# Dropping waits on PE, ACT and DVE that look implied by other waits, and folding the down-weight load and output-store semaphores into one

A Trainium2 kernel in raw Bass, reviewed for correctness before it was run.

## The reference

~~~python
import numpy as np
import jax
import jax.numpy as jnp
def _softmax(x, axis=-1):
    return jax.nn.softmax(x, axis=axis)
def _gelu(x):
    return jax.nn.gelu(x, approximate=True)
def _silu(x):
    return jax.nn.silu(x)
def _sigmoid(x):
    return jax.nn.sigmoid(x)
def _layernorm(x, axis=-1, eps=1e-05):
    m = jnp.mean(x, axis=axis, keepdims=True)
    v = jnp.var(x, axis=axis, keepdims=True)
    return (x - m) / jnp.sqrt(v + eps)
def _scatter_add(tgt, idx, src, axis=0):
    return tgt.at[idx].add(src)
def _segment_sum(src, seg, n):
    return jax.ops.segment_sum(src, seg, n)
kernel_name = 'mk_seq_preln_d1_jaxref_r8_da3bb0'
def setup_inputs(seed: int=0):
    np.random.seed(seed)
    _w = jnp.asarray
    def _L0_attn_setup():
        import jax, jax.numpy as jnp
        import numpy as np
        D_MODEL = 128
        NUM_HEADS = 16
        OMEGA_0 = 30.0
        D_K = D_MODEL // NUM_HEADS
        def _siren_uniform(key, shape, fan_in, omega_0=OMEGA_0):
            bound = np.sqrt(6.0 / fan_in) / omega_0
            return jax.random.uniform(key, shape, minval=-bound, maxval=bound, dtype=jnp.float32)
        key = jax.random.key(seed)
        ks = jax.random.split(key, 9)
        B, S = (2, 256)
        x = jax.random.normal(ks[0], (B, S, D_MODEL), dtype=jnp.float32)
        Wq = _siren_uniform(ks[1], (D_MODEL, D_MODEL), D_MODEL)
        bq = _siren_uniform(ks[2], (D_MODEL,), D_MODEL)
        Wk = _siren_uniform(ks[3], (D_MODEL, D_MODEL), D_MODEL)
        bk = _siren_uniform(ks[4], (D_MODEL,), D_MODEL)
        Wv = _siren_uniform(ks[5], (D_MODEL, D_MODEL), D_MODEL)
        bv = _siren_uniform(ks[6], (D_MODEL,), D_MODEL)
        Wo = _siren_uniform(ks[7], (D_MODEL, D_MODEL), D_MODEL)
        bo = _siren_uniform(ks[8], (D_MODEL,), D_MODEL)
        return {'x': x, 'Wq': Wq, 'bq': bq, 'Wk': Wk, 'bk': bk, 'Wv': Wv, 'bv': bv, 'Wo': Wo, 'bo': bo}
    _L0_attn_in = _L0_attn_setup()
    def _L0_ffn_setup():
        import jax, jax.numpy as jnp
        import numpy as np
        B, S, H, I, E_ROUTED, TOP_K = (8, 256, 128, 256, 8, 2)
        def _expert(x, Wg, Wu, Wd):
            return jax.nn.silu(x @ Wg.T) * (x @ Wu.T) @ Wd.T
        key = jax.random.key(seed)
        ks = jax.random.split(key, 9)
        s = 0.02
        return {'x': jax.random.normal(ks[0], (B, S, H), dtype=jnp.float32), 'Wg_s': jax.random.normal(ks[1], (I, H), dtype=jnp.float32) * s, 'Wu_s': jax.random.normal(ks[2], (I, H), dtype=jnp.float32) * s, 'Wd_s': jax.random.normal(ks[3], (H, I), dtype=jnp.float32) * s, 'Wg': jax.random.normal(ks[4], (E_ROUTED, I, H), dtype=jnp.float32) * s, 'Wu': jax.random.normal(ks[5], (E_ROUTED, I, H), dtype=jnp.float32) * s, 'Wd': jax.random.normal(ks[6], (E_ROUTED, H, I), dtype=jnp.float32) * s, 'Wr': jax.random.normal(ks[7], (E_ROUTED, H), dtype=jnp.float32) * s, 'rb': jnp.zeros((E_ROUTED,), dtype=jnp.float32)}
    _L0_ffn_in = _L0_ffn_setup()
    _d = {'L0_attn_x': _L0_attn_in['x'], 'L0_attn_Wq': _L0_attn_in['Wq'], 'L0_attn_bq': _L0_attn_in['bq'], 'L0_attn_Wk': _L0_attn_in['Wk'], 'L0_attn_bk': _L0_attn_in['bk'], 'L0_attn_Wv': _L0_attn_in['Wv'], 'L0_attn_bv': _L0_attn_in['bv'], 'L0_attn_Wo': _L0_attn_in['Wo'], 'L0_attn_bo': _L0_attn_in['bo'], 'L0_ffn_Wg_s': _L0_ffn_in['Wg_s'], 'L0_ffn_Wu_s': _L0_ffn_in['Wu_s'], 'L0_ffn_Wd_s': _L0_ffn_in['Wd_s'], 'L0_ffn_Wg': _L0_ffn_in['Wg'], 'L0_ffn_Wu': _L0_ffn_in['Wu'], 'L0_ffn_Wd': _L0_ffn_in['Wd'], 'L0_ffn_Wr': _L0_ffn_in['Wr'], 'L0_ffn_rb': _L0_ffn_in['rb']}
    _x0 = _d['L0_attn_x']
    _d['L0_attn_x'] = jax.random.normal(jax.random.fold_in(jax.random.key(seed), 1), (8, 512, 128), dtype=_x0.dtype)
    del _x0
    return _d
def reference(L0_attn_x, L0_attn_Wq, L0_attn_bq, L0_attn_Wk, L0_attn_bk, L0_attn_Wv, L0_attn_bv, L0_attn_Wo, L0_attn_bo, L0_ffn_Wg_s, L0_ffn_Wu_s, L0_ffn_Wd_s, L0_ffn_Wg, L0_ffn_Wu, L0_ffn_Wd, L0_ffn_Wr, L0_ffn_rb):
    def _L0_attn_ref(x, Wq, bq, Wk, bk, Wv, bv, Wo, bo):
        import jax, jax.numpy as jnp
        import numpy as np
        D_MODEL = 128
        NUM_HEADS = 16
        OMEGA_0 = 30.0
        D_K = D_MODEL // NUM_HEADS
        def _siren_uniform(key, shape, fan_in, omega_0=OMEGA_0):
            bound = np.sqrt(6.0 / fan_in) / omega_0
            return jax.random.uniform(key, shape, minval=-bound, maxval=bound, dtype=jnp.float32)
        B, S, _ = x.shape
        scale = np.sqrt(D_K).astype(np.float32)
        def proj(W, b):
            y = jnp.einsum('bsd,ed->bse', x, W) + b
            return y.reshape(B, S, NUM_HEADS, D_K).transpose(0, 2, 1, 3)
        Q = proj(Wq, bq)
        K = proj(Wk, bk)
        V = proj(Wv, bv)
        logits = jnp.einsum('bhqd,bhkd->bhqk', Q, K) / scale
        attn = jnp.sin(OMEGA_0 * logits)
        out = jnp.einsum('bhqk,bhkd->bhqd', attn, V)
        out = out.transpose(0, 2, 1, 3).reshape(B, S, D_MODEL)
        return jnp.einsum('bsd,ed->bse', out, Wo) + bo
    def _L0_ffn_ref(x, Wg_s, Wu_s, Wd_s, Wg, Wu, Wd, Wr, rb):
        import jax, jax.numpy as jnp
        import numpy as np
        B, S, H, I, E_ROUTED, TOP_K = (8, 256, 128, 256, 8, 2)
        def _expert(x, Wg, Wu, Wd):
            return jax.nn.silu(x @ Wg.T) * (x @ Wu.T) @ Wd.T
        shared = _expert(x, Wg_s, Wu_s, Wd_s)
        logits = jnp.einsum('bsh,eh->bse', x, Wr) + rb
        probs = jax.nn.sigmoid(logits)
        scores, idx = jax.lax.top_k(probs, TOP_K)
        cw = (jax.nn.one_hot(idx, E_ROUTED, dtype=x.dtype) * scores[..., None]).sum(-2)
        out = shared
        for e in range(E_ROUTED):
            out = out + cw[..., e:e + 1] * _expert(x, Wg[e], Wu[e], Wd[e])
        return out
    x = L0_attn_x
    x = x + _L0_attn_ref(_layernorm(x, axis=-1), L0_attn_Wq, L0_attn_bq, L0_attn_Wk, L0_attn_bk, L0_attn_Wv, L0_attn_bv, L0_attn_Wo, L0_attn_bo)
    x = x + _L0_ffn_ref(_layernorm(x, axis=-1), L0_ffn_Wg_s, L0_ffn_Wu_s, L0_ffn_Wd_s, L0_ffn_Wg, L0_ffn_Wu, L0_ffn_Wd, L0_ffn_Wr, L0_ffn_rb)
    return x
_drawn_inputs = setup_inputs
def setup_inputs(seed=0):
    import zlib
    import numpy as np
    out = dict(_drawn_inputs(seed))
    spreads = {'L0_ffn_rb': (0.0, 0.8)}
    factors = {'L0_attn_Wq': 7.256,
     'L0_attn_bq': 8.0,
     'L0_attn_Wk': 7.384,
     'L0_attn_bk': 8.0,
     'L0_attn_Wv': 7.331,
     'L0_attn_bv': 8.0,
     'L0_attn_Wo': 7.152,
     'L0_attn_bo': 8.0,
     'L0_ffn_Wg_s': 6.649,
     'L0_ffn_Wu_s': 6.455,
     'L0_ffn_Wd_s': 6.399,
     'L0_ffn_Wg': 8.0,
     'L0_ffn_Wu': 8.0,
     'L0_ffn_Wd': 8.0,
     'L0_ffn_Wr': 8.0}
    for name, (base, spread) in spreads.items():
        noise = np.random.default_rng([zlib.crc32(name.encode()), seed]).standard_normal(out[name].shape)
        drawn = base * np.exp(spread * noise) if base else spread * noise
        out[name] = jnp.asarray(drawn.astype(out[name].dtype))
    for name, factor in factors.items():
        out[name] = (out[name] * factor).astype(out[name].dtype)
    return out
~~~

## The kernel before

This version passed the check below.

~~~python
from contextlib import ExitStack
import numpy as np
import concourse.bass as bass
from concourse import mybir
ALU = mybir.AluOpType
ACT = mybir.ActivationFunctionType
F32 = mybir.dt.float32
F16 = mybir.dt.float16
U32 = mybir.dt.uint32
P = 128
ROWS, SEQ, DM = 8, 512, 128
HEADS, DK = 16, 8
GROUPS, PER = 4, 4
TT = SEQ // P
EXP, HID, CH = 9, 256, 2
ROUTED = EXP - 1
PAD = ROUTED + 6
EPS = 1e-5
GRID = 256.0
MAGIC = 1.5 * 2.0 ** 31
KSCALE = 16.0
QSCALE = (GRID / KSCALE) * 30.0 / (np.sqrt(DK) * 2.0 * np.pi)
SIN_SCALE = -float(np.nextafter(np.float32(2.0 * np.pi / GRID), np.float32(0.0)))
XSCALE, WSCALE = 256.0, 64.0
UNSCALE = 1.0 / (XSCALE * WSCALE)
HALVES = 2 * GROUPS * TT
UNITS = HALVES // 2
PIECES = EXP * CH
S_OUT = 2
S_XT2 = 4
S_ROUTE = 5
S_TOP = 6
S_LN1, S_APPLY1 = 0, 1
S_XT1, S_Q, S_K, S_V = 2, 3, 4, 5
S_FFN = 7
def piece_slot(p):
    return S_FFN + (p * (HALVES - 2 - S_FFN)) // (PIECES - 1)
PIECES_AT = [[p for p in range(PIECES) if piece_slot(p) == s] for s in range(HALVES)]
DOWN_AT = [[p for p in range(PIECES) if (piece_slot(p + 1) if p + 1 < PIECES else HALVES - 1) == s]
           for s in range(HALVES)]
def round_on_vector(u):
    return u % 4 == 3
VROUNDS = [sum(round_on_vector(x) for x in range(u)) for u in range(HALVES + 1)]
SROUNDS = [u - VROUNDS[u] for u in range(HALVES + 1)]
def sine_attention_moe_kernel(nc, x, wq, bq, wk, bk, wv, bv, wo, bo, wgu, wd, wr, rb, ident, out):
    with ExitStack() as ctx:
        def sb(name, shape, dt=F32):
            return ctx.enter_context(nc.sbuf_tensor(name, shape, dt))
        def ps(name, shape):
            return ctx.enter_context(nc.psum_tensor(name, shape, F32))
        def sem(name):
            return ctx.enter_context(nc.semaphore(name))
        score = [ps(f"score{i}", [P, 2, SEQ]) for i in range(2)]
        o_ps = ps("o_ps", [P, SEQ])
        g_ps = ps("g_ps", [P, SEQ])
        u_ps = ps("u_ps", [P, SEQ])
        d_ps = ps("d_ps", [P, SEQ])
        x_all = sb("x_all", [P, ROWS * TT * DM])
        keys = [sb(f"keys{i}", [P, HEADS, SEQ], F16) for i in range(2)]
        queries = [sb(f"queries{i}", [P, GROUPS, SEQ], F16) for i in range(2)]
        vals = [sb(f"vals{i}", [P, TT, HEADS * 32]) for i in range(2)]
        phase = [sb(f"phase{i}", [P, 2, SEQ]) for i in range(4)]
        attn = [sb(f"attn{i}", [P, PER, SEQ]) for i in range(2)]
        wgu_f = sb("wgu_f", [P, EXP * 2 * HID])
        wgu_hi = sb("wgu_hi", [P, EXP * 2 * HID], F16)
        wgu_lo = sb("wgu_lo", [P, EXP * 2 * HID], F16)
        wd_s = sb("wd_s", [P, EXP, CH, DM])
        wq_s, wk_s, wv_s, wo_s, id_s = (sb(n, [P, DM]) for n in ("wq_s", "wk_s", "wv_s", "wo_s", "id_s"))
        bv_s, bo_s = sb("bv_s", [P, DM]), sb("bo_s", [P, DM])
        bq_s, bk_s, bqs, bks = (sb(n, [P, 1]) for n in ("bq_s", "bk_s", "bqs", "bks"))
        wr_s, rb_s = sb("wr_s", [P, ROUTED]), sb("rb_s", [P, ROUTED])
        stats = [sb(f"stats{i}", [P, TT, 6]) for i in range(2)]
        mv = [sb(f"mv{i}", [P, TT, 2]) for i in range(2)]
        var_eps = [sb(f"var_eps{i}", [P, TT]) for i in range(2)]
        rstd = [sb(f"rstd{i}", [P, TT]) for i in range(2)]
        xn = [sb(f"xn{i}", [P, TT, DM]) for i in range(2)]
        turn_v, turn_p = sb("turn_v", [P, 1]), sb("turn_p", [P, 1])
        minus_half = sb("minus_half", [P, TT])
        xn_t = sb("xn_t", [P, SEQ])
        qf, kf = sb("qf", [P, SEQ]), sb("kf", [P, SEQ])
        parts = {n: sb(n, [P, SEQ], F16) for n in ("q_hi", "q_lo", "k_hi", "k_lo")}
        o_t = sb("o_t", [P, SEQ])
        x2_t = sb("x2_t", [P, SEQ])
        x2_hi, x2_lo = sb("x2_hi", [P, SEQ], F16), sb("x2_lo", [P, SEQ], F16)
        gate = [sb(f"gate{i}", [P, SEQ]) for i in range(2)]
        hid = [sb(f"hid{i}", [P, SEQ]) for i in range(2)]
        scaled = [sb(f"scaled{i}", [P, TT, DM]) for i in range(2)]
        acc = sb("acc", [P, TT, DM])
        logit, tanh_z = sb("logit", [P, TT, ROUTED]), sb("tanh_z", [P, TT, ROUTED])
        prob, rest = sb("prob", [P, TT, PAD]), sb("rest", [P, TT, PAD])
        top8, wanted = sb("top8", [P, TT, 8]), sb("wanted", [P, TT, 8])
        weight = sb("weight", [P, TT, ROUTED])
        q_dram = nc.dram_tensor("q_parts", (2 * P, SEQ), F16, kind="Internal").ap()
        k_dram = nc.dram_tensor("k_parts", (2 * P, SEQ), F16, kind="Internal").ap()
        ld_x0, ld_x, ld_id, ld_wqk, ld_wv, ld_small, ld_wo, ld_gu, ld_d, ld_r = (
            sem(n) for n in ("ld_x0", "ld_x", "ld_id", "ld_wqk", "ld_wv", "ld_small", "ld_wo", "ld_gu", "ld_d", "ld_r"))
        consts = sem("consts")
        zero_k = sem("zero_k")
        bias_ready = sem("bias_ready")
        weights_split = sem("weights_split")
        split_step = sem("split_step")
        stats_done = [sem(f"stats_done{i}") for i in range(2)]
        mv_done = [sem(f"mv_done{i}") for i in range(2)]
        var_ready = [sem(f"var_ready{i}") for i in range(2)]
        rstd_ready = [sem(f"rstd_ready{i}") for i in range(2)]
        xn_ready = [sem(f"xn_ready{i}") for i in range(2)]
        res_ready = sem("res_ready")
        xt1_done, xt_ready = sem("xt1_done"), sem("xt_ready")
        q_done, k_done, v_done = sem("q_done"), sem("k_done"), sem("v_done")
        qf_ready, kf_ready, v_ready = sem("qf_ready"), sem("kf_ready"), sem("v_ready")
        q_hi_ready, k_hi_ready = sem("q_hi_ready"), sem("k_hi_ready")
        q_split, k_split = sem("q_split"), sem("k_split")
        q_stored, k_stored = sem("q_stored"), sem("k_stored")
        q_loaded, k_loaded = sem("q_loaded"), sem("k_loaded")
        scored = sem("scored")
        rounded_s, rounded_v = sem("rounded_s"), sem("rounded_v")
        reduced = sem("reduced")
        sined = sem("sined")
        summed = sem("summed")
        o_ready, y_done, x1_done = sem("o_ready"), sem("y_done"), sem("x1_done")
        xt2_done, x2_ready, x2_hi_ready, x2_lo_ready = (sem(n) for n in ("xt2_done", "x2_ready", "x2_hi_ready", "x2_lo_ready"))
        r_done, logit_ready, tanh_ready = sem("r_done"), sem("logit_ready"), sem("tanh_ready")
        prob_ready, top_ready, wanted_ready, rest_ready, weight_ready = (
            sem(n) for n in ("prob_ready", "top_ready", "wanted_ready", "rest_ready", "weight_ready"))
        gate_done, up_done, gate_ready, hid_ready, down_done = (
            sem(n) for n in ("gate_done", "up_done", "gate_ready", "hid_ready", "down_done"))
        scaled_ready = sem("scaled_ready")
        acc_added = sem("acc_added")
        stored = sem("stored")
        def x_row(b):
            return x_all[:, bass.ds(b * (TT * DM), TT * DM)]
        def x_tile(b, t):
            return x_all[:, bass.ds(b * (TT * DM) + t * DM, DM)]
        block = ctx.enter_context(nc.Block())
        def held(eng, value):
            return value if isinstance(value, int) else eng.snap(value)
        def steps(eng, prologue, step, epilogue):
            prologue()
            step(0, 0, True, False)
            with eng.Fori(0, (ROWS - 2) // 2) as i:
                step(i * 2 + 1, 1, False, False)
                step(i * 2 + 2, 0, False, False)
            step(ROWS - 1, 1, False, True)
            epilogue()
        @block.sync
        def _(sync):
            x_tiles = x.rearrange("b (t p) d -> p b t d", p=P)
            out_rows = out.rearrange("b (t p) d -> b p t d", p=P)
            sync.dma_start(x_row(0).rearrange("p (t d) -> p t d", t=TT), x_tiles[:, 0]).then_inc(ld_x0, 16)
            sync.dma_start(wq_s[:, :], wq).then_inc(ld_wqk, 16)
            sync.dma_start(wk_s[:, :], wk).then_inc(ld_wqk, 16)
            sync.dma_start(wv_s[:, :], wv).then_inc(ld_wv, 16)
            for b in range(1, ROWS):
                sync.dma_start(x_all[:, b * TT * DM:(b + 1) * TT * DM].rearrange("p (t d) -> p t d", t=TT),
                               x_tiles[:, b]).then_inc(ld_x, 16)
            sync.dma_start(wgu_f[:, :].rearrange("p (e c) -> p e c", e=EXP),
                           wgu.rearrange("e p c -> p e c")).then_inc(ld_gu, 16)
            sync.dma_start(wo_s[:, :], wo).then_inc(ld_wo, 16)
            sync.dma_start(wd_s[:, :, :, :], wd.rearrange("e (c p) n -> p e c n", p=P)).then_inc(ld_d, 16)
            def spread(split_count, stored_count, par, name, split, stored_, loaded, dram):
                sync.wait_ge(split, split_count)
                for part, half in enumerate(("hi", "lo")):
                    sync.dma_start(dram[part * P:(part + 1) * P, :], parts[f"{name}_{half}"][:, :]).then_inc(stored_, 16)
                sync.wait_ge(stored_, stored_count)
                rows = dram.rearrange("(s j a d) t -> s a d j t", s=2, j=GROUPS, a=PER)
                whole = dram.rearrange("(s j r) t -> s r j t", s=2, j=GROUPS)
                for g in range(4):
                    if name == "q":
                        sync.dma_start(queries[par][32 * g:32 * g + 32, :, :], whole[g // 2]).then_inc(loaded, 16)
                    else:
                        for a in range(PER):
                            r = 32 * g + DK * a
                            sync.dma_start(keys[par][r:r + DK, a::PER, :], rows[g % 2, a]).then_inc(loaded, 16)
            def prepare(n, par, first):
                split_count, stored_count = held(sync, n + 1), held(sync, n * 32 + 32)
                spread(split_count, stored_count, par, "q", q_split, q_stored, q_loaded, q_dram)
                if first:
                    sync.wait_ge(zero_k, 1)
                spread(split_count, stored_count, par, "k", k_split, k_stored, k_loaded, k_dram)
            def store(j):
                row, count = held(sync, j), held(sync, j * ROUTED + ROUTED)
                sync.wait_ge(acc_added, count)
                sync.dma_start(out_rows[bass.ds(row, 1)].rearrange("a p t d -> p (a t) d"), acc[:, :, :]).then_inc(stored, 16)
            def prologue():
                prepare(0, 0, True)
            def step(b, par, first, last):
                if not last:
                    if first:
                        sync.wait_ge(consts, 1)
                    prepare(b + 1, 1 - par, first)
                if not first:
                    store(b - 1)
            def epilogue():
                store(ROWS - 1)
                sync.wait_ge(stored, 16 * ROWS)
                sync.wait_ge(q_stored, 32 * ROWS)
                sync.wait_ge(k_stored, 32 * ROWS)
            steps(sync, prologue, step, epilogue)
        @block.tensor
        def _(pe):
            def transposes(n, which, bank):
                pe.wait_ge(xn_ready[which], n + 1)
                for t in range(TT):
                    mm = pe.transpose(bank[:, t * P:(t + 1) * P], xn[which][:, t, :], id_s[:, :])
                return mm
            def xt1(n, first):
                if not first:
                    pe.wait_ge(scaled_ready, (n - 2) * EXP)
                transposes(n, 0, d_ps).then_inc(xt1_done, 1)
            def project_q(n):
                pe.wait_ge(xt_ready, n + 1)
                pe.matmul(d_ps[:, :], wq_s[:, :], xn_t[:, :], start=True, stop=True).then_inc(q_done, 1)
            def project_k(n):
                pe.wait_ge(qf_ready, n + 1)
                pe.matmul(d_ps[:, :], wk_s[:, :], xn_t[:, :], start=True, stop=True).then_inc(k_done, 1)
            def project_v(n):
                pe.wait_ge(kf_ready, n + 1)
                for t in range(TT):
                    mm = pe.matmul(d_ps[:, t * P:(t + 1) * P], xn_t[:, t * P:(t + 1) * P], wv_s[:, :],
                                   start=True, stop=True)
                mm.then_inc(v_done, 1)
            def scores(b, par, u, first):
                j, kt, pair = u // 2 // TT, u // 2 % TT, u % 2
                if u == 0:
                    pe.wait_ge(q_loaded, b * 64 + 64)
                    pe.wait_ge(k_loaded, b * 256 + 256)
                if not (first and u < 2):
                    pe.wait_ge(reduced, b * HALVES + u - 1)
                for i in range(2):
                    mm = pe.matmul(score[u % 2][:, i, :], keys[par][:, j * PER + 2 * pair + i, kt * P:(kt + 1) * P],
                                   queries[par][:, j, :], start=True, stop=True)
                mm.then_inc(scored, 1)
            def sum_values(b, par, k, first):
                j, kt = k // TT, k % TT
                pe.wait_ge(sined, b * HALVES + 2 * k + 2)
                if k == 0:
                    pe.wait_ge(v_ready, b + 1)
                    if not first:
                        pe.wait_ge(o_ready, b)
                for a in range(PER):
                    h = (j * PER + a) * 32
                    mm = pe.matmul(o_ps[32 * a:32 * a + 32, :], vals[par][:, kt, h:h + 32], attn[k % 2][:, a, :],
                                   start=(k == 0), stop=(k == UNITS - 1))
                mm.then_inc(summed, 1)
            def project_out(j):
                pe.wait_ge(o_ready, j + 1)
                pe.wait_ge(gate_ready, j * PIECES)
                for t in range(TT):
                    mm = pe.matmul(g_ps[:, t * P:(t + 1) * P], o_t[:, t * P:(t + 1) * P], wo_s[:, :],
                                   start=True, stop=True)
                mm.then_inc(y_done, 1)
            def xt2(j):
                pe.wait_ge(hid_ready, j * PIECES)
                transposes(j, 1, u_ps).then_inc(xt2_done, 1)
            def route(j):
                pe.wait_ge(x2_ready, j + 1)
                pe.wait_ge(x1_done, j + 1)
                for t in range(TT):
                    mm = pe.matmul(g_ps[:, t * ROUTED:(t + 1) * ROUTED], x2_t[:, t * P:(t + 1) * P], wr_s[:, :],
                                   start=True, stop=True)
                mm.then_inc(r_done, 1)
            def gate_up(j, p):
                e, c = p // CH, p % CH
                if p == 0:
                    pe.wait_ge(x2_lo_ready, j + 1)
                    pe.wait_ge(logit_ready, j + 1)
                for bank, off, free, done in ((g_ps, 0, gate_ready, gate_done), (u_ps, HID, hid_ready, up_done)):
                    if p:
                        pe.wait_ge(free, j * PIECES + p)
                    w = e * 2 * HID + off + c * P
                    pe.matmul(bank[:, :], wgu_hi[:, w:w + P], x2_hi[:, :], start=True, stop=False)
                    pe.matmul(bank[:, :], wgu_hi[:, w:w + P], x2_lo[:, :], start=False, stop=False)
                    pe.matmul(bank[:, :], wgu_lo[:, w:w + P], x2_hi[:, :], start=False, stop=True).then_inc(done, 1)
            def down(j, p, prepared):
                e, c = p // CH, p % CH
                pe.wait_ge(hid_ready, j * PIECES + p + 1)
                if p == 0 and prepared:
                    pe.wait_ge(v_ready, j + 3)
                if c == 0 and e:
                    pe.wait_ge(scaled_ready, j * EXP + e)
                for t in range(TT):
                    mm = pe.matmul(d_ps[:, t * P:(t + 1) * P], hid[p % 2][:, t * P:(t + 1) * P], wd_s[:, e, c, :],
                                   start=(c == 0 and t == 0), stop=(c == CH - 1 and t == TT - 1),
                                   skip_group_check=True)
                mm.then_inc(down_done, 1)
            def prologue():
                pe.wait_ge(ld_id, 16)
                xt1(0, True)
                pe.wait_ge(ld_wqk, 32)
                project_q(0)
                project_k(0)
                pe.wait_ge(ld_wv, 16)
                project_v(0)
            def experts_slot(j, s, prepared):
                for p in PIECES_AT[s]:
                    gate_up(j, p)
                for p in DOWN_AT[s]:
                    down(j, p, prepared)
            def step(b, par, first, last):
                for s in range(HALVES):
                    scores(b, par, s, first)
                    if s == 1 and not first:
                        sum_values(b - 1, 1 - par, UNITS - 1, False)
                    elif s % 2 and s > 1:
                        sum_values(b, par, (s - 3) // 2, first)
                    if s == S_OUT and not first:
                        project_out(b - 1)
                    if s == S_XT2 and not first:
                        xt2(b - 1)
                    if s == S_ROUTE and not first:
                        route(b - 1)
                    if not last:
                        if s == S_XT1:
                            xt1(b + 1, first)
                        if s == S_Q:
                            project_q(b + 1)
                        if s == S_K:
                            project_k(b + 1)
                        if s == S_V:
                            project_v(b + 1)
                    if not first:
                        experts_slot(b - 1, s, not last)
                if first:
                    for q in (ld_wo, ld_d, ld_r):
                        pe.wait_ge(q, 16)
                    pe.wait_ge(weights_split, 1)
            def epilogue():
                j = ROWS - 1
                sum_values(j, 1, UNITS - 1, False)
                project_out(j)
                xt2(j)
                route(j)
                for s in range(S_FFN, HALVES):
                    experts_slot(j, s, False)
            steps(pe, prologue, step, epilogue)
        @block.scalar
        def _(act):
            act.dma_start(id_s[:, :], ident).then_inc(ld_id, 16)
            act.dma_start(bq_s[:, :], bq).then_inc(ld_small, 16)
            act.dma_start(bk_s[:, :], bk).then_inc(ld_small, 16)
            act.dma_start(bv_s[:, :], bv.partition_broadcast(P)).then_inc(ld_small, 16)
            act.dma_start(bo_s[:, :], bo.partition_broadcast(P)).then_inc(ld_small, 16)
            act.dma_start(rb_s[:, :], rb.partition_broadcast(P)).then_inc(ld_small, 16)
            act.dma_start(wr_s[:, :], wr).then_inc(ld_r, 16)
            def copy_xt(n, first):
                act.wait_ge(xt1_done, n + 1)
                if not first:
                    act.wait_ge(v_done, n)
                act.activation(xn_t[:, :], d_ps[:, :], ACT.Copy).then_inc(xt_ready, 1)
            def scale_q(n, first):
                act.wait_ge(q_done, n + 1)
                if not first:
                    act.wait_ge(q_split, n)
                act.activation(qf[:, :], d_ps[:, :], ACT.Identity, bias=bqs[:, 0:1], scale=float(QSCALE)).then_inc(qf_ready, 1)
            def scale_k(n, first):
                act.wait_ge(k_done, n + 1)
                if not first:
                    act.wait_ge(k_split, n)
                act.activation(kf[:, :], d_ps[:, :], ACT.Identity, bias=bks[:, 0:1], scale=KSCALE).then_inc(kf_ready, 1)
            def round_turns(b, u):
                act.wait_ge(scored, b * HALVES + u + 1)
                act.activation(phase[u % 4][:, :, :], score[u % 2][:, :, :], ACT.Copy, bias=MAGIC).then_inc(rounded_s, 1)
            def sine(b, u, first):
                k = u // 2
                act.wait_ge(reduced, b * HALVES + u + 1)
                if not (first and k < 2):
                    act.wait_ge(summed, b * UNITS + k - 1)
                act.activation(attn[k % 2][:, 2 * (u % 2):2 * (u % 2) + 2, :], phase[u % 4][:, :, :], ACT.Sin,
                               scale=SIN_SCALE).then_inc(sined, 1)
            def copy_o(j):
                act.wait_ge(summed, j * UNITS + UNITS)
                act.wait_ge(y_done, j)
                act.activation(o_t[:, :], o_ps[:, :], ACT.Copy).then_inc(o_ready, 1)
            def copy_x2(j):
                act.wait_ge(xt2_done, j + 1)
                act.wait_ge(up_done, j * PIECES)
                act.activation(x2_t[:, :], u_ps[:, :], ACT.Copy, scale=XSCALE).then_inc(x2_ready, 1)
                act.activation(x2_hi[:, :], u_ps[:, :], ACT.Copy, scale=XSCALE).then_inc(x2_hi_ready, 1)
            def tanh_half(j):
                act.wait_ge(logit_ready, j + 1)
                act.activation(tanh_z[:, :, :], logit[:, :, :], ACT.Tanh, scale=0.5).then_inc(tanh_ready, 1)
            def silu(j, p):
                act.wait_ge(gate_done, j * PIECES + p + 1)
                if p >= 2:
                    act.wait_ge(hid_ready, j * PIECES + p - 1)
                act.activation(gate[p % 2][:, :], g_ps[:, :], ACT.Silu, scale=UNSCALE).then_inc(gate_ready, 1)
            def prologue():
                act.preload_act_table(ACT.Silu)
                act.wait_ge(ld_small, 80)
                act.activation(bqs[:, :], bq_s[:, :], ACT.Copy, scale=float(QSCALE)).then_inc(bias_ready, 1)
                act.activation(bks[:, :], bk_s[:, :], ACT.Copy, scale=KSCALE).then_inc(bias_ready, 1)
                act.wait_ge(bias_ready, 2)
                copy_xt(0, True)
                scale_q(0, True)
                scale_k(0, True)
            def step(b, par, first, last):
                for s in range(HALVES):
                    if not round_on_vector(s):
                        round_turns(b, s)
                    if s:
                        sine(b, s - 1, first)
                    elif not first:
                        sine(b - 1, HALVES - 1, False)
                    if s == 1 and not first:
                        copy_o(b - 1)
                    if s == S_XT2 and not first:
                        copy_x2(b - 1)
                    if s == S_TOP and not first:
                        tanh_half(b - 1)
                    if not last:
                        if s == S_XT1:
                            copy_xt(b + 1, False)
                        if s == S_Q:
                            scale_q(b + 1, False)
                        if s == S_K:
                            scale_k(b + 1, False)
                    if not first:
                        for p in PIECES_AT[s]:
                            silu(b - 1, p)
            def epilogue():
                j = ROWS - 1
                sine(j, HALVES - 1, False)
                copy_o(j)
                copy_x2(j)
                tanh_half(j)
                for p in range(PIECES):
                    silu(j, p)
            steps(act, prologue, step, epilogue)
        @block.vector
        def _(dve):
            def turn_after(signal, count):
                dve.wait_ge(signal, count)
                dve.memset(turn_v[:, :], 0.0)
            def norm_stats(n, which):
                for t in range(TT):
                    ins = dve.bn_stats(stats[which][:, t, :], x_tile(n, t))
                ins.then_inc(stats_done[which], 1)
                turn_after(stats_done[which], n + 1)
                for t in range(TT):
                    ins = dve.bn_aggr(mv[which][:, t, :], stats[which][:, t, :])
                ins.then_inc(mv_done[which], 1)
                dve.wait_ge(mv_done[which], n + 1)
                dve.tensor_scalar(var_eps[which][:, :], mv[which][:, :, 1], EPS, None, ALU.add).then_inc(var_ready[which], 1)
            def norm_apply(n, which, first):
                dve.wait_ge(rstd_ready[which], n + 1)
                if not first:
                    dve.wait_ge((xt1_done, xt2_done)[which], n)
                for t in range(TT):
                    ins = dve.tensor_scalar(xn[which][:, t, :], x_tile(n, t), mv[which][:, t, 0:1],
                                            rstd[which][:, t:t + 1], ALU.subtract, ALU.mult)
                ins.then_inc(xn_ready[which], 1)
            def place_v(n, par):
                dve.wait_ge(v_done, n + 1)
                for t in range(TT):
                    src = d_ps[:, t * P:(t + 1) * P].rearrange("p (a j d) -> p a j d", a=PER, j=GROUPS)
                    bias = bv_s[:, :].rearrange("p (a j d) -> p a j d", a=PER, j=GROUPS)
                    base = vals[par][:, t, :]
                    dst = bass.AP(base.tensor, base.offset, [base.ap[0], [32, PER], [PER * 32 + DK, GROUPS], [1, DK]])
                    ins = dve.tensor_tensor(dst, src, bias, ALU.add)
                ins.then_inc(v_ready, 1)
            def round_turns(b, u, first):
                dve.wait_ge(scored, b * HALVES + u + 1)
                if not (first and u < 4):
                    dve.wait_ge(sined, b * HALVES + u - 3)
                dve.tensor_scalar(phase[u % 4][:, :, :], score[u % 2][:, :, :], MAGIC, None, ALU.add).then_inc(rounded_v, 1)
            def reduce_turns(b, u):
                if round_on_vector(u):
                    dve.wait_ge(rounded_v, b * VROUNDS[HALVES] + VROUNDS[u] + 1)
                else:
                    dve.wait_ge(rounded_s, b * SROUNDS[HALVES] + SROUNDS[u] + 1)
                dve.scalar_tensor_tensor(out=phase[u % 4][:, :, :], in0=phase[u % 4][:, :, :], scalar=MAGIC,
                                         in1=score[u % 2][:, :, :], op0=ALU.subtract, op1=ALU.subtract).then_inc(reduced, 1)
            def residual(j):
                dve.wait_ge(y_done, j + 1)
                dve.wait_ge(res_ready, j + 1)
                dve.tensor_tensor(x_row(j), g_ps[:, :], x_row(j), ALU.add).then_inc(x1_done, 1)
                turn_after(x1_done, j + 1)
            def split_x2(j):
                dve.wait_ge(x2_hi_ready, j + 1)
                dve.wait_ge(up_done, j * PIECES)
                dve.tensor_tensor(x2_lo[:, :], x2_t[:, :], x2_hi[:, :], ALU.subtract).then_inc(x2_lo_ready, 1)
            def logits(j):
                dve.wait_ge(r_done, j + 1)
                bias = rb_s[:, :].unsqueeze(1).broadcast_to([P, TT, ROUTED])
                dve.scalar_tensor_tensor(out=logit[:, :, :], in0=g_ps[:, 0:TT * ROUTED].rearrange("p (t e) -> p t e", t=TT),
                                         scalar=1.0 / XSCALE, in1=bias, op0=ALU.mult, op1=ALU.add).then_inc(logit_ready, 1)
            def top_two(j):
                dve.wait_ge(tanh_ready, j + 1)
                dve.tensor_scalar(prob[:, :, 0:ROUTED], tanh_z[:, :, :], 0.5, 0.5, ALU.mult, ALU.add).then_inc(prob_ready, 1)
                turn_after(prob_ready, j + 1)
                for t in range(TT):
                    ins = dve.max(top8[:, t, :], prob[:, t, 0:ROUTED])
                ins.then_inc(top_ready, 1)
                dve.wait_ge(top_ready, j + 1)
                dve.tensor_copy(wanted[:, :, 0:2], top8[:, :, 0:2]).then_inc(wanted_ready, 1)
                turn_after(wanted_ready, j + 1)
                for t in range(TT):
                    ins = dve.match_replace(rest[:, t, :], wanted[:, t, :], prob[:, t, :], 0.0)
                ins.then_inc(rest_ready, 1)
                dve.wait_ge(rest_ready, j + 1)
                dve.tensor_tensor(weight[:, :, :], prob[:, :, 0:ROUTED], rest[:, :, 0:ROUTED], ALU.subtract).then_inc(weight_ready, 1)
            def hidden(j, p):
                dve.wait_ge(up_done, j * PIECES + p + 1)
                dve.wait_ge(gate_ready, j * PIECES + p + 1)
                if p >= 2:
                    dve.wait_ge(down_done, j * PIECES + p - 1)
                dve.scalar_tensor_tensor(out=hid[p % 2][:, :], in0=u_ps[:, :], scalar=UNSCALE, in1=gate[p % 2][:, :],
                                         op0=ALU.mult, op1=ALU.mult).then_inc(hid_ready, 1)
            def weigh(j, e):
                dve.wait_ge(down_done, j * PIECES + CH * (e + 1))
                d = d_ps[:, :].rearrange("p (t n) -> p t n", t=TT)
                if e == 0:
                    dve.wait_ge(stored, j * 16)
                    dve.tensor_tensor(acc[:, :, :].rearrange("p t n -> p (t n)"), d_ps[:, :], x_row(j), ALU.add).then_inc(scaled_ready, 1)
                    return
                if e > 2:
                    dve.wait_ge(acc_added, j * ROUTED + e - 2)
                if e == 1:
                    dve.wait_ge(weight_ready, j + 1)
                w = weight[:, :, e - 1:e].broadcast_to([P, TT, DM])
                dve.tensor_tensor(scaled[e % 2][:, :, :], d, w, ALU.mult).then_inc(scaled_ready, 1)
            def experts_slot(j, s):
                for p in PIECES_AT[s]:
                    hidden(j, p)
                for p in DOWN_AT[s]:
                    if p % CH == CH - 1:
                        weigh(j, p // CH)
            def prologue():
                dve.memset(keys[0][:, :, :].rearrange("p h t -> p (h t)").bitcast(U32), 0).then_inc(zero_k, 1)
                dve.wait_ge(ld_x0, 16)
                norm_stats(0, 0)
                norm_apply(0, 0, True)
                dve.wait_ge(ld_small, 80)
                dve.wait_ge(consts, 1)
                place_v(0, 0)
            def step(b, par, first, last):
                if first:
                    dve.wait_ge(ld_x, 16 * (ROWS - 1))
                for s in range(HALVES):
                    if round_on_vector(s):
                        round_turns(b, s, first)
                    reduce_turns(b, s)
                    if s == S_OUT and not first:
                        residual(b - 1)
                        norm_stats(b - 1, 1)
                    if s == S_XT2 and not first:
                        norm_apply(b - 1, 1, False)
                    if s == S_ROUTE and not first:
                        split_x2(b - 1)
                        logits(b - 1)
                    if s == S_TOP and not first:
                        top_two(b - 1)
                    if not last:
                        if s == S_LN1:
                            norm_stats(b + 1, 0)
                        if s == S_APPLY1:
                            norm_apply(b + 1, 0, False)
                        if s == S_V:
                            place_v(b + 1, 1 - par)
                    if not first:
                        experts_slot(b - 1, s)
            def epilogue():
                j = ROWS - 1
                residual(j)
                norm_stats(j, 1)
                norm_apply(j, 1, False)
                split_x2(j)
                logits(j)
                top_two(j)
                for s in range(S_FFN, HALVES):
                    experts_slot(j, s)
            steps(dve, prologue, step, epilogue)
        @block.gpsimd
        def _(pool):
            def inv_sqrt(n, which):
                pool.wait_ge(var_ready[which], n + 1)
                pool.tensor_tensor(rstd[which][:, :], var_eps[which][:, :], minus_half[:, :], ALU.pow).then_inc(rstd_ready[which], 1)
            def add_bo(n):
                pool.wait_ge(xn_ready[0], n + 1)
                row = x_row(n).rearrange("p (t d) -> p t d", t=TT)
                pool.tensor_tensor(row, row, bo_s[:, :].unsqueeze(1).broadcast_to([P, TT, DM]), ALU.add).then_inc(res_ready, 1)
            def split(n, name, full, ready, hi_ready, done, stored_, first):
                pool.wait_ge(ready, n + 1)
                if not first:
                    pool.wait_ge(stored_, n * 32)
                pool.tensor_tensor(turn_p[:, :], minus_half[:, 0:1], minus_half[:, 0:1], ALU.add)
                pool.tensor_copy(parts[f"{name}_hi"][:, :], full[:, :]).then_inc(hi_ready, 1)
                pool.wait_ge(hi_ready, n + 1)
                pool.tensor_tensor(parts[f"{name}_lo"][:, :], full[:, :], parts[f"{name}_hi"][:, :], ALU.subtract).then_inc(done, 1)
            def prepare(n, first):
                inv_sqrt(n, 0)
                split(n, "q", qf, qf_ready, q_hi_ready, q_split, q_stored, first)
                split(n, "k", kf, kf_ready, k_hi_ready, k_split, k_stored, first)
                add_bo(n)
            def add_experts(j):
                for r in range(ROUTED):
                    pool.wait_ge(scaled_ready, j * EXP + r + 2)
                    if r:
                        pool.wait_ge(acc_added, j * ROUTED + r)
                    pool.tensor_tensor(acc[:, :, :], acc[:, :, :], scaled[(r + 1) % 2][:, :, :], ALU.add).then_inc(acc_added, 1)
            def prologue():
                pool.memset(minus_half[:, :], -0.5)
                pool.memset(wanted[:, :, :], -1.0)
                pool.memset(prob[:, :, :], -1.0)
                pool.memset(vals[0][:, :, :], 0.0)
                pool.memset(vals[1][:, :, :], 0.0)
                pool.memset(keys[1][:, :, :].rearrange("p h t -> p (h t)").bitcast(U32), 0).then_inc(consts, 1)
                pool.wait_ge(consts, 1)
                pool.wait_ge(ld_small, 80)
                prepare(0, True)
                pool.wait_ge(ld_gu, 16)
                pool.tensor_scalar(wgu_f[:, :], wgu_f[:, :], WSCALE, 1.0, ALU.mult, ALU.mult).then_inc(split_step, 1)
                pool.wait_ge(split_step, 1)
                pool.tensor_copy(wgu_hi[:, :], wgu_f[:, :]).then_inc(split_step, 1)
                pool.wait_ge(split_step, 2)
                pool.tensor_tensor(wgu_lo[:, :], wgu_f[:, :], wgu_hi[:, :], ALU.subtract).then_inc(weights_split, 1)
            def step(b, par, first, last):
                if not last:
                    inv_sqrt(b + 1, 0)
                if not first:
                    inv_sqrt(b - 1, 1)
                if not last:
                    split(b + 1, "q", qf, qf_ready, q_hi_ready, q_split, q_stored, False)
                    split(b + 1, "k", kf, kf_ready, k_hi_ready, k_split, k_stored, False)
                    add_bo(b + 1)
                if not first:
                    add_experts(b - 1)
            def epilogue():
                inv_sqrt(ROWS - 1, 1)
                add_experts(ROWS - 1)
            steps(pool, prologue, step, epilogue)
def kernel(L0_attn_x, L0_attn_Wq, L0_attn_bq, L0_attn_Wk, L0_attn_bk, L0_attn_Wv, L0_attn_bv, L0_attn_Wo, L0_attn_bo,
           L0_ffn_Wg_s, L0_ffn_Wu_s, L0_ffn_Wd_s, L0_ffn_Wg, L0_ffn_Wu, L0_ffn_Wd, L0_ffn_Wr, L0_ffn_rb):
    import concourse.bacc as _bacc
    from concourse.bass_utils import run_bass_kernel_spmd as _run
    order = np.arange(DM).reshape(PER, GROUPS, DK).transpose(1, 0, 2).reshape(-1)
    gate = np.concatenate([np.asarray(L0_ffn_Wg_s)[None], np.asarray(L0_ffn_Wg)]).transpose(0, 2, 1)
    up = np.concatenate([np.asarray(L0_ffn_Wu_s)[None], np.asarray(L0_ffn_Wu)]).transpose(0, 2, 1)
    down = np.concatenate([np.asarray(L0_ffn_Wd_s)[None], np.asarray(L0_ffn_Wd)]).transpose(0, 2, 1)
    arrays = {
        "x": np.asarray(L0_attn_x),
        "wq": np.asarray(L0_attn_Wq)[order].T, "bq": np.asarray(L0_attn_bq)[order].reshape(DM, 1),
        "wk": np.asarray(L0_attn_Wk)[order].T, "bk": np.asarray(L0_attn_bk)[order].reshape(DM, 1),
        "wv": np.asarray(L0_attn_Wv).T, "bv": np.asarray(L0_attn_bv),
        "wo": np.asarray(L0_attn_Wo).T, "bo": np.asarray(L0_attn_bo),
        "wgu": np.concatenate([gate, up], axis=2), "wd": down,
        "wr": np.asarray(L0_ffn_Wr).T, "rb": np.asarray(L0_ffn_rb),
        "ident": np.eye(P, dtype=np.float32),
    }
    nc = _bacc.Bacc("TRN2", target_bir_lowering=False, num_devices=1)
    arrays = {f"in_{n}": np.ascontiguousarray(a) for n, a in arrays.items()}
    args = [nc.dram_tensor(n, a.shape, mybir.dt.from_np(a.dtype), kind="ExternalInput").ap() for n, a in arrays.items()]
    out = nc.dram_tensor("out", (ROWS, SEQ, DM), F32, kind="ExternalOutput").ap()
    sine_attention_moe_kernel(nc, *args, out)
    return _run(nc, [arrays], core_ids=[0]).results[0]["out"]
~~~

## The change

The kernel pipelines sine attention for one row against the mixture-of-experts layer of the row before, with hand-written semaphores across five engines. This version removes cross-engine waits whose ordering already follows from another wait on the same engine together with in-order execution. It also replaces `ld_d` and `stored` with one semaphore, `acc_free`: the down-weight load gives the first 16 and each row's output store gives 16 more. The aim is fewer wait instructions in the unrolled slots and one semaphore fewer, with the arithmetic unchanged.

~~~diff
--- before.py
+++ after.py
@@ -91,10 +91,10 @@
         top8, wanted = sb("top8", [P, TT, 8]), sb("wanted", [P, TT, 8])
         weight = sb("weight", [P, TT, ROUTED])
         q_dram = nc.dram_tensor("q_parts", (2 * P, SEQ), F16, kind="Internal").ap()
         k_dram = nc.dram_tensor("k_parts", (2 * P, SEQ), F16, kind="Internal").ap()
-        ld_x0, ld_x, ld_id, ld_wqk, ld_wv, ld_small, ld_wo, ld_gu, ld_d, ld_r = (
-            sem(n) for n in ("ld_x0", "ld_x", "ld_id", "ld_wqk", "ld_wv", "ld_small", "ld_wo", "ld_gu", "ld_d", "ld_r"))
+        ld_x0, ld_x, ld_id, ld_wqk, ld_wv, ld_small, ld_wo, ld_gu, ld_r = (
+            sem(n) for n in ("ld_x0", "ld_x", "ld_id", "ld_wqk", "ld_wv", "ld_small", "ld_wo", "ld_gu", "ld_r"))
         consts = sem("consts")
         zero_k = sem("zero_k")
         bias_ready = sem("bias_ready")
         weights_split = sem("weights_split")
@@ -125,9 +125,9 @@
         gate_done, up_done, gate_ready, hid_ready, down_done = (
             sem(n) for n in ("gate_done", "up_done", "gate_ready", "hid_ready", "down_done"))
         scaled_ready = sem("scaled_ready")
         acc_added = sem("acc_added")
-        stored = sem("stored")
+        acc_free = sem("acc_free")
         def x_row(b):
             return x_all[:, bass.ds(b * (TT * DM), TT * DM)]
         def x_tile(b, t):
             return x_all[:, bass.ds(b * (TT * DM) + t * DM, DM)]
@@ -155,9 +155,9 @@
                                x_tiles[:, b]).then_inc(ld_x, 16)
             sync.dma_start(wgu_f[:, :].rearrange("p (e c) -> p e c", e=EXP),
                            wgu.rearrange("e p c -> p e c")).then_inc(ld_gu, 16)
             sync.dma_start(wo_s[:, :], wo).then_inc(ld_wo, 16)
-            sync.dma_start(wd_s[:, :, :, :], wd.rearrange("e (c p) n -> p e c n", p=P)).then_inc(ld_d, 16)
+            sync.dma_start(wd_s[:, :, :, :], wd.rearrange("e (c p) n -> p e c n", p=P)).then_inc(acc_free, 16)
             def spread(split_count, stored_count, par, name, split, stored_, loaded, dram):
                 sync.wait_ge(split, split_count)
                 for part, half in enumerate(("hi", "lo")):
                     sync.dma_start(dram[part * P:(part + 1) * P, :], parts[f"{name}_{half}"][:, :]).then_inc(stored_, 16)
@@ -179,9 +179,9 @@
                 spread(split_count, stored_count, par, "k", k_split, k_stored, k_loaded, k_dram)
             def store(j):
                 row, count = held(sync, j), held(sync, j * ROUTED + ROUTED)
                 sync.wait_ge(acc_added, count)
-                sync.dma_start(out_rows[bass.ds(row, 1)].rearrange("a p t d -> p (a t) d"), acc[:, :, :]).then_inc(stored, 16)
+                sync.dma_start(out_rows[bass.ds(row, 1)].rearrange("a p t d -> p (a t) d"), acc[:, :, :]).then_inc(acc_free, 16)
             def prologue():
                 prepare(0, 0, True)
             def step(b, par, first, last):
                 if not last:
@@ -191,9 +191,9 @@
                 if not first:
                     store(b - 1)
             def epilogue():
                 store(ROWS - 1)
-                sync.wait_ge(stored, 16 * ROWS)
+                sync.wait_ge(acc_free, 16 * ROWS + 16)
                 sync.wait_ge(q_stored, 32 * ROWS)
                 sync.wait_ge(k_stored, 32 * ROWS)
             steps(sync, prologue, step, epilogue)
         @block.tensor
@@ -202,11 +202,9 @@
                 pe.wait_ge(xn_ready[which], n + 1)
                 for t in range(TT):
                     mm = pe.transpose(bank[:, t * P:(t + 1) * P], xn[which][:, t, :], id_s[:, :])
                 return mm
-            def xt1(n, first):
-                if not first:
-                    pe.wait_ge(scaled_ready, (n - 2) * EXP)
+            def xt1(n):
                 transposes(n, 0, d_ps).then_inc(xt1_done, 1)
             def project_q(n):
                 pe.wait_ge(xt_ready, n + 1)
                 pe.matmul(d_ps[:, :], wq_s[:, :], xn_t[:, :], start=True, stop=True).then_inc(q_done, 1)
@@ -243,15 +241,13 @@
                                    start=(k == 0), stop=(k == UNITS - 1))
                 mm.then_inc(summed, 1)
             def project_out(j):
                 pe.wait_ge(o_ready, j + 1)
-                pe.wait_ge(gate_ready, j * PIECES)
                 for t in range(TT):
                     mm = pe.matmul(g_ps[:, t * P:(t + 1) * P], o_t[:, t * P:(t + 1) * P], wo_s[:, :],
                                    start=True, stop=True)
                 mm.then_inc(y_done, 1)
             def xt2(j):
-                pe.wait_ge(hid_ready, j * PIECES)
                 transposes(j, 1, u_ps).then_inc(xt2_done, 1)
             def route(j):
                 pe.wait_ge(x2_ready, j + 1)
                 pe.wait_ge(x1_done, j + 1)
@@ -284,9 +280,9 @@
                                    skip_group_check=True)
                 mm.then_inc(down_done, 1)
             def prologue():
                 pe.wait_ge(ld_id, 16)
-                xt1(0, True)
+                xt1(0)
                 pe.wait_ge(ld_wqk, 32)
                 project_q(0)
                 project_k(0)
                 pe.wait_ge(ld_wv, 16)
@@ -310,9 +306,9 @@
                     if s == S_ROUTE and not first:
                         route(b - 1)
                     if not last:
                         if s == S_XT1:
-                            xt1(b + 1, first)
+                            xt1(b + 1)
                         if s == S_Q:
                             project_q(b + 1)
                         if s == S_K:
                             project_k(b + 1)
@@ -320,9 +316,9 @@
                             project_v(b + 1)
                     if not first:
                         experts_slot(b - 1, s, not last)
                 if first:
-                    for q in (ld_wo, ld_d, ld_r):
+                    for q in (ld_wo, acc_free, ld_r):
                         pe.wait_ge(q, 16)
                     pe.wait_ge(weights_split, 1)
             def epilogue():
                 j = ROWS - 1
@@ -368,13 +364,11 @@
                 act.activation(attn[k % 2][:, 2 * (u % 2):2 * (u % 2) + 2, :], phase[u % 4][:, :, :], ACT.Sin,
                                scale=SIN_SCALE).then_inc(sined, 1)
             def copy_o(j):
                 act.wait_ge(summed, j * UNITS + UNITS)
-                act.wait_ge(y_done, j)
                 act.activation(o_t[:, :], o_ps[:, :], ACT.Copy).then_inc(o_ready, 1)
             def copy_x2(j):
                 act.wait_ge(xt2_done, j + 1)
-                act.wait_ge(up_done, j * PIECES)
                 act.activation(x2_t[:, :], u_ps[:, :], ACT.Copy, scale=XSCALE).then_inc(x2_ready, 1)
                 act.activation(x2_hi[:, :], u_ps[:, :], ACT.Copy, scale=XSCALE).then_inc(x2_hi_ready, 1)
             def tanh_half(j):
                 act.wait_ge(logit_ready, j + 1)
@@ -442,10 +436,10 @@
                 dve.wait_ge(mv_done[which], n + 1)
                 dve.tensor_scalar(var_eps[which][:, :], mv[which][:, :, 1], EPS, None, ALU.add).then_inc(var_ready[which], 1)
             def norm_apply(n, which, first):
                 dve.wait_ge(rstd_ready[which], n + 1)
-                if not first:
-                    dve.wait_ge((xt1_done, xt2_done)[which], n)
+                if which == 0 and not first:
+                    dve.wait_ge(xt1_done, n)
                 for t in range(TT):
                     ins = dve.tensor_scalar(xn[which][:, t, :], x_tile(n, t), mv[which][:, t, 0:1],
                                             rstd[which][:, t:t + 1], ALU.subtract, ALU.mult)
                 ins.then_inc(xn_ready[which], 1)
@@ -476,9 +470,8 @@
                 dve.tensor_tensor(x_row(j), g_ps[:, :], x_row(j), ALU.add).then_inc(x1_done, 1)
                 turn_after(x1_done, j + 1)
             def split_x2(j):
                 dve.wait_ge(x2_hi_ready, j + 1)
-                dve.wait_ge(up_done, j * PIECES)
                 dve.tensor_tensor(x2_lo[:, :], x2_t[:, :], x2_hi[:, :], ALU.subtract).then_inc(x2_lo_ready, 1)
             def logits(j):
                 dve.wait_ge(r_done, j + 1)
                 bias = rb_s[:, :].unsqueeze(1).broadcast_to([P, TT, ROUTED])
@@ -509,9 +502,9 @@
             def weigh(j, e):
                 dve.wait_ge(down_done, j * PIECES + CH * (e + 1))
                 d = d_ps[:, :].rearrange("p (t n) -> p t n", t=TT)
                 if e == 0:
-                    dve.wait_ge(stored, j * 16)
+                    dve.wait_ge(acc_free, j * 16 + 16)
                     dve.tensor_tensor(acc[:, :, :].rearrange("p t n -> p (t n)"), d_ps[:, :], x_row(j), ALU.add).then_inc(scaled_ready, 1)
                     return
                 if e > 2:
                     dve.wait_ge(acc_added, j * ROUTED + e - 2)
~~~

## The check

The check is the build for the chip, then a run in the instruction-level simulator with its race detector on. The run must end, and the outputs must be finite and agree with the reference within bounds. The ways it can end:

A. it passes
B. a data race: two accesses to the same memory (SBUF, PSUM or DRAM) that nothing orders, a PSUM bank conflict among them
C. a semaphore race: a wait that different increments can meet, or an increment or clear that is not ordered with a wait and can change what the wait sees
D. deadlock or hang: instructions wait on each other for ever, whether the build finds the cycle, the simulator stops, or the run times out
E. NaN or inf turns up in an output or on the way
F. wrong values: finite, but they differ from the reference by more than the check allows
G. a read of memory that was never written or still holds another tile's data, or an access out of bounds
H. the build refuses the kernel: no space, an operand or instruction that the hardware rules do not allow, or a check of the builder such as low-precision accumulation
I. the chip stops the program with an error

## The review, before the run

Nothing arithmetic changes. The question is whether each deleted wait is dominated by a remaining one, and whether `acc_free` counts correctly. In-order completion within an engine is already relied on by the passing version: four `bn_stats` carry one increment, and `split_x2` reads `x2_t` after waiting on `x2_hi_ready`, not on `x2_ready`.

**Deleted waits, with b the step and j = b-1**

- `xt1(n)`, n = b+1, overwrites `d_ps`. The last reader is `weigh(b-2, 8)`, in DVE slot 31 of step b-1. `transposes` waits `xn_ready[0] >= n+1`, raised by `norm_apply(b+1, 0)` in DVE slot 1 of step b, which is later in DVE order. `scores(b, 2)` also waits for `reduced >= b*32+1`, again later DVE work. The old code already used this argument for `xt1(1)` against the `place_v(0)` read. Safe.
- `project_out(j)` overwrites `g_ps`, last read by `silu(j-1, 17)` in ACT slot 30 of step b-1. `o_ready >= j+1` comes from `copy_o(j)` in ACT slot 1 of step b. PE has also passed `hid_ready` for piece 17, which itself followed `gate_ready`. Safe.
- `xt2(j)` overwrites `u_ps`, last read by `hidden(j-1, 17)`. PE waited for exactly that in `down(j-1, 17)`, and `xn_ready[1]` is later on DVE. Safe.
- `copy_o(j)` overwrites `o_t`, read by `project_out(j-1)`. `summed >= j*16+16` is raised by a later PE matmul. Safe.
- `copy_x2(j)` overwrites `x2_t` and `x2_hi`. PE readers precede `xt2(j)` in PE order, so `xt2_done` covers them. The DVE reader `split_x2(j-1)` is covered because PE waited `x2_lo_ready` before `gate_up(j-1, 0)`. Safe.
- `norm_apply(n, 1)` overwrites `xn[1]`, read by `xt2(n-1)`. `residual(n)` runs earlier on DVE and waits `y_done >= n+1`, which PE raises after `xt2(n-1)`. `which == 0` keeps its `xt1_done` wait. Safe.
- `split_x2(j)` overwrites `x2_lo`. DVE already waited `up_done >= j*18` in `hidden(j-1, 17)`. Safe.

The epilogue has the same order: every engine finishes step 7, including row 6's experts, before row 7's tail. The `Fori` passes cover b = 1..6 with the same per-engine sequence, so the argument holds over the back edge.

**`acc_free`, the place that deserves the least trust**

- Increments: 16 from the `wd_s` load and 8 × 16 from the stores, 144 in all. The last wait is `16 * ROWS + 16` = 144.
- PE waits 16 at the end of step 0. Store 0 cannot have supplied it: store 0 needs `acc_added >= 8`, hence the experts of row 0, which PE issues in step 1.
- The load is therefore complete before store 0 is issued, through PE, `down_done`, `scaled_ready` and `acc_added`.
- `weigh(j, 0)` waits `j * 16 + 16`: the load plus stores 0..j-1, which is what rewriting `acc` needs. For j = 0 it is 16, already reached. For j = 7 it is 128.
- Store j cannot contribute to that wait, since it follows `weigh(j, 0)`. Store j+1 follows `weigh(j+1, 0)`, which needs store j complete. No two DMAs on this semaphore are in flight together, so partial counts cannot mix.
- The load is issued in sync's preamble before any wait, so the new DVE wait at j = 0 cannot deadlock.

**Other checks**

- No use of `ld_d` or `stored` remains; the unpacking has nine names for nine semaphores; both `xt1` calls match the new signature.
- `j * 16 + 16` is the same kind of loop-register expression as the other DVE waits.
- Shapes, dtypes, banks, initialisation and numerics are untouched.

Chances: A 94%, B 2%, C 2%, D 0.5%, E 0.2%, F 0.4%, G 0.2%, H 0.5%, I 0.2%.

Forecast: A.

## The result

The version passed the check.

## Why

The version passed, and the code gives a reason for each deleted wait. A later wait on the same engine, or an earlier wait followed by program order, already implies it. The passing version before the change relied on the same in-order completion: in `norm_stats`, four `bn_stats` share one increment.

**Exact duplicates.** `down(j-1, 17)` waits `hid_ready` at `(j-1)*18 + 17 + 1`, which is `j*18`. That is the value of the wait removed from `xt2(j)`. `hidden(j-1, 17)` waits `up_done` at the same `j*18`, which is the wait removed from `split_x2(j)`.

**Waits covered by order**
- `d_ps`: `weigh(b-2, 8)` is in DVE slot 31 of step b-1. `xt1(b+1)` runs in step b behind `pe.wait_ge(xn_ready[which], n + 1)`, which `norm_apply(b+1, 0)` raises later on DVE. `scores(b, 2)` has also waited for `reduced` from step b.
- `g_ps`: the last `silu` of row j-1 precedes `copy_o(j)` on ACT. `project_out(j)` waits `o_ready` at j+1, which `copy_o(j)` raises.
- `o_t`: `copy_o(j)` waits for `summed` from a matmul that PE runs after `project_out(j-1)`.
- `x2_t` and `x2_hi`: the PE readers precede `xt2(j)`. The DVE reader `split_x2(j-1)` is covered because PE waited `x2_lo_ready` in `gate_up(j-1, 0)`.
- `xn[1]`: `residual(n)` waits `y_done` at n+1, which PE raises after `xt2(n-1)`.

**The merged semaphore.** `acc_free` receives 16 from the `wd_s` load and 8 × 16 from the stores, 144 in all, which equals `16 * ROWS + 16`. Its DMAs form a chain:
- The load is complete before PE leaves step 0.
- Store 0 needs `acc_added` at 8, hence the experts of row 0, which PE starts in step 1.
- Store j+1 needs `weigh(j+1, 0)`, which waits `(j+1)*16 + 16`: the load and stores 0 to j.

No two of these DMAs are in flight at once, so no wait can be met by a mixture of partial counts.

The same wait also guards `scaled`. `weigh(j, 1)` and `weigh(j, 2)` carry no `acc_added` wait. They reuse the buffers that Pool read for experts 7 and 8 of row j-1. Store j-1 is issued only after `acc_added` reaches `j*8`, so its completion covers both reads.

**Slips that would have broken it** (not run)
- Leaving `j * 16` in `weigh`: the load would stand in for store j-1, so DVE could overwrite `acc` while that store still reads it.
- Leaving `16 * ROWS` in sync's epilogue: the program could pass that wait with the last store unfinished.
- Dropping PE's wait for 16 on `acc_free` at the end of step 0 is likely not one of them: no other wait on PE names the load's semaphore, but the q stores that sync waits for before it issues the loads behind `q_loaded` come after the `wd_s` load on the same queue.

The evidence does not settle which of the overlapping orderings the race detector used, or whether the change saves time. No run with a single wait removed is shown.

## On a chip

The pass leaves open whether the deleted waits are safe under real engine timing, since they rest on in-order completion on PE, ACT and DVE. The Trainium skill's TensorE page states that matmuls start and complete in program order and that the ACT and DVE queues are strict FIFO, which supports the argument, though strict FIFO describes the queues and is not a statement about completion on ACT and DVE. No chip run is shown.

## The review in hindsight

The forecast was right. Two steps decided it. One was finding for each deleted wait a named wait that dominates it, with the values worked out: the waits removed from `xt2` and `split_x2` turn out to be repeated, at the same value `j*18`, elsewhere on the same engine. The other was the chain through `acc_free`, which ended in "No two DMAs on this semaphore are in flight together".

One point is left out. The review describes the wait in `weigh(j, 0)` as "what rewriting `acc` needs" and stops there. That wait also keeps `weigh(j, 1)` and `weigh(j, 2)` from overwriting `scaled` buffers that Pool may still be reading for the previous row. A second path leads the same way: `norm_apply(j, 1)` waits for `rstd_ready[1]` at j+1, which Pool raises after `add_experts(j-1)` in its program order. The line `if e > 2:` shows that the first two weighted experts have no `acc_added` wait of their own. The count `j * 16 + 16` happens to cover this too, so the omission did not change the forecast.

## What to carry to other kernels

When waits are deleted as redundant, name for each one the wait that remains, the engine it is on and its value, and list every reader of the buffer, not only the one the old wait named. When a load and a stream of stores come to share one semaphore, shift every threshold that counts stores by the load's 16. Then check that each DMA is complete before the next is issued: the Trainium skill's DMA page says that two in flight on one semaphore can meet a wait with mixed partial counts. Look also for buffers that the rewritten wait guards only indirectly, as `scaled` here.
